# A change to a kernel

A Trainium2 kernel in Tile for eight cores. Each change is traced through the code before it is run; then its result is given, and at the end why.

## The inputs

From the reference program:

~~~python
kernel_name = 'mk_metaformer_d1_conv_nchw384_0df0a3'
~~~

The reference program's inputs, by name, type and shape, before any split over the cores:

~~~text
x: bfloat16 [8, 384, 32, 32]
L0_conv_qkv_w: bfloat16 [384, 1152]
L0_conv_qkv_b: bfloat16 [1152]
L0_conv_proj_w: bfloat16 [384, 384]
L0_conv_proj_b: bfloat16 [384]
L0_conv_mlp_w1: bfloat16 [2, 192]
L0_conv_mlp_b1: bfloat16 [192]
L0_conv_mlp_w2: bfloat16 [192, 8]
L0_conv_mlp_b2: bfloat16 [8]
L0_ffn_W1: bfloat16 [1536, 384]
L0_ffn_b1: bfloat16 [1536]
L0_ffn_W2: bfloat16 [384, 1536]
L0_ffn_b2: bfloat16 [384]
~~~

## The kernel

This version passes the check below. Parts that the changes do not touch are left out, as marked.

~~~python
from contextlib import ExitStack
import ml_dtypes
import numpy as np
import concourse.bass as bass
from concourse import mybir
from concourse.libnrt import PhysicalAddress, get_dma_mask_from_physical, logical_to_physical_core_id
F = mybir.dt.float32
B = mybir.dt.bfloat16
ACT = mybir.ActivationFunctionType
ALU = mybir.AluOpType
AX = mybir.AxisListType
ET = mybir.EngineType
LIM = 127.99999
SHIFT = 60.0
SC = 48.0 ** -0.5
def input_shard_spec():
    return {"x": (("core_a", "core_b", "hbm"), None, None, None)}
def fl(ap):
    return ap.rearrange("p a b -> p (a b)")
def _consts():
    u, cc = np.meshgrid(31.0 - np.arange(63), 31.0 - np.arange(64), indexing="ij")
    rel = np.stack([u.reshape(-1), cc.reshape(-1), np.full(4032, 31.0)]).astype(ml_dtypes.bfloat16)
    return rel
def _group_masks():
    p, m = np.arange(128)[:, None], np.arange(12)[None]
    row = m * 128 + p
    m1 = -np.stack([(row // 307 == g) / (307.0 * 384.0) for g in range(5)], 1)
    m2 = -np.stack([(row[:, :3] // 76 == g) / (76.0 * 1536.0) for g in range(5)], 1)
    return np.concatenate([m1.reshape(128, 60), m2.reshape(128, 15)], 1).astype(np.float32)
def kernel(tc, ins, outs):
# ... lines 31 to 35 left out
    W1, b1, W2, b2 = ins["L0_ffn_W1"], ins["L0_ffn_b1"], ins["L0_ffn_W2"], ins["L0_ffn_b2"]
    egrid = nc.dram_tensor("egrid", [8, 4032], B)
    bgrid = nc.dram_tensor("bgrid", [8, 4032], F)
# ... lines 39 to 43 left out
    with tc.sbuf_pool(name="c", bufs=1) as c, tc.sbuf_pool(name="w", bufs=2) as w, \
# ... lines 45 to 50 left out
        ones = c.tile([128, 128], B, name="ones")
        nc.vector.memset(ones[:], 1.0)
        warm = c.tile([128, 512], B, name="warm")
        nc.vector.memset(warm[:], 1.0)
        rel = ep.tile([128, 4032], B, name="rel")
        w1s = c.tile([128, 192], B, name="w1s")
        for g in range(2):
            nc.sync.dma_start(out=w1s[32 * g:32 * g + 2], in_=mw1[:, :])
            nc.sync.dma_start(out=w1s[32 * g + 2:32 * g + 3], in_=mb1[:].unsqueeze(0))
            nc.gpsimd.dma_start(out=rel[32 * g:32 * g + 3], in_=reld[:, :])
        xt = c.tile([128, 3, 1024], B, name="xt")
        xv = x[0].rearrange("(k p) h w -> p k (h w)", p=128)
# ... lines 63 to 65 left out
        idb = c.tile([128, 128], B, name="idb")
        nc.sync.dma_start(out=idb[:], in_=idbd[:, :])
        w2b = c.tile([128, 3, 8], B, name="w2b")
        nc.vector.memset(w2b[:], 0.0)
        wraw = c.tile([128, 3, 1152], B, name="wraw")
        nc.sync.dma_start(out=wraw[:], in_=qkv_w[:, :].rearrange("(k p) n -> p k n", p=128))
        nc.sync.dma_start(out=w2b[:, 0], in_=mw2[0:128, :])
        nc.sync.dma_start(out=w2b[0:64, 1], in_=mw2[128:192, :])
        nc.sync.dma_start(out=w2b[64:128, 2], in_=mw2[128:192, :])
        bqb = c.tile([128, 8], B, name="bqb")
        nc.vector.memset(bqb[:], 0.0)
        for hh in range(2):
            nc.sync.dma_start(
                out=bqb[hh * 64:hh * 64 + 48, 0:4],
                in_=qkv_b[0:384].rearrange("(j e d) -> e d j", e=2, d=48)[hh])
        idf = c.tile([128, 128], F, name="idf")
        nc.sync.dma_start(out=idf[:], in_=idd[:, :])
        w1t = c.tile([128, 3, 1536], B, name="w1t")
        nc.sync.dma_start_transpose(out=w1t[:], in_=W1[:, :])
        w2t = c.tile([128, 12, 384], B, name="w2t")
        nc.sync.dma_start_transpose(out=w2t[:], in_=W2[:, :])
        for hh in range(2):
            nc.sync.dma_start(
                out=bqb[hh * 64:hh * 64 + 48, 4:8],
                in_=qkv_b[768:1152].rearrange("(j e d) -> e d j", e=2, d=48)[hh])
        small = c.tile([128, 18], B, name="small")
        nc.sync.dma_start(out=small[:, 0:3], in_=proj_b[:].rearrange("(k p) -> p k", p=128))
        nc.sync.dma_start(out=small[:, 3:6], in_=b2[:].rearrange("(k p) -> p k", p=128))
        nc.sync.dma_start(out=small[:, 6:18], in_=b1[:].rearrange("(k p) -> p k", p=128))
        gmk = c.tile([128, 75], F, name="gmk")
        nc.sync.dma_start(out=gmk[:], in_=gmd[:, :])
        b2r = c.tile([1, 384], B, name="b2r")
        nc.sync.dma_start(out=b2r[:], in_=b2[:].unsqueeze(0))
        b1r = c.tile([1, 128], B, name="b1r")
        nc.sync.dma_start(out=b1r[:], in_=b1[1408:1536].unsqueeze(0))
        onesf = c.tile([128, 128], F, name="onesf")
        nc.vector.memset(onesf[:], 1.0)
        mhalf = c.tile([128, 4], F, name="mhalf")
        nc.vector.memset(mhalf[:], -0.5)
        w2f = c.tile([128, 3, 32], F, name="w2f")
        nc.vector.memset(w2f[:], 0.0)
        qT = [c.tile([128, 1024], B, name=f"qT{j}") for j in range(4)]
        kT = [c.tile([128, 1024], B, name=f"kT{j}") for j in range(4)]
        vs = [c.tile([128, 8, 2, 64], B, name=f"vs{j}") for j in range(4)]
        wqk = [c.tile([128, 3, 2, 2, 64], B, name=f"wqk{j}") for j in range(4)]
# ... lines 111 to 113 left out
        wp = c.tile([128, 4, 384], B, name="wp")
        nc.gpsimd.memset(wp[:], 0.0)
        xn = c.tile([128, 3, 1024], B, name="xn", tag="xn")
        hidA = ep.tile([128, 4, 1008], F, name="hidA")
        hidB = ep.tile([128, 2, 1008], F, name="hidB")
        def warmup(ap, n):
            for _ in range(n):
                nc.tensor.matmul(ap, lhsT=ones[:], rhs=warm[:], start=True, stop=True)
        def relmm(i, pre):
            ps = psS.tile([128, 2, 512], F, name="ps", tag="s")
            warmup(ps[:, 0], pre)
            for e in range(1 if i < 4 else 2):
                for m in range(2):
                    g = slice(32 * m, 32 * m + 3)
                    if i < 4:
                        o = i * 1008 + m * 504
                        nc.tensor.matmul(ps[:, m, 0:504], lhsT=w1s[g, 0:128], rhs=rel[g, o:o + 504],
                                         start=True, stop=True)
                    else:
                        o = (2 * e + i - 4) * 1008 + m * 504
                        nc.tensor.matmul(ps[64 * e:64 * e + 64, m, 0:504], lhsT=w1s[g, 128:192],
                                         rhs=rel[g, o:o + 504], start=True, stop=True, skip_group_check=True)
            dst = hidA[:, i] if i < 4 else hidB[:, i - 4]
            nc.scalar.activation(dst.rearrange("p (m f) -> p m f", m=2), ps[:, :, 0:504], ACT.Gelu, scale=1.0 / 31.0)
        gp = []
        def gridmm(kc):
            for m in range(2):
                for q in range(4):
                    hid = hidA[:, q] if kc == 0 else hidB[:, q % 2]
                    nc.tensor.matmul(gp[m][32 * q:32 * q + 32, 0:504], lhsT=w2f[:, 0 if kc == 0 else 1 + q // 2],
                                     rhs=hid[:, m * 504:m * 504 + 504],
                                     start=(kc == 0), stop=(kc == 1), skip_group_check=True)
        def ln_sq(src, n):
            sq = w.tile([128, 3, 512], B, name="sq", tag="sq")
            sl = slice(n * 512, (n + 1) * 512)
            nc.vector.tensor_tensor(sq[:], src[:, :, sl], src[:, :, sl], op=ALU.mult)
            return sq
        def ln_sum(src, n, sq, pool, tag):
            ps = pool.tile([128, 512], F, name="lns", tag=tag)
            for i in range(4):
                for k in range(3):
                    o = n * 512 + i * 128
                    nc.tensor.matmul(ps[:, i:i + 1], lhsT=src[:, k, o:o + 128], rhs=ones[:, 0:1],
                                     start=(k == 0), stop=(k == 2), skip_group_check=True)
            for i in range(4):
                for k in range(3):
                    nc.tensor.matmul(ps[:, 4 + i:5 + i], lhsT=sq[:, k, i * 128:(i + 1) * 128], rhs=ones[:, 0:1],
                                     start=(k == 0), stop=(k == 2), skip_group_check=True)
            return ps
        def ln_small(ps, eps):
            s8 = w.tile([128, 8], F, name="s8", tag="s8")
            nc.vector.tensor_scalar(s8[:], ps[:, 0:8], 1.0 / 384.0, None, op0=ALU.mult)
            hl = w.tile([128, 12], B, name="hl", tag="hl")
            m2 = w.tile([128, 4], F, name="m2", tag="m2")
            nc.vector.tensor_tensor(m2[:], s8[:, 0:4], s8[:, 0:4], op=ALU.mult)
            var = w.tile([128, 4], F, name="var", tag="var")
# ... lines 170 to 175 left out
        def bcol(ap):
            return ap.broadcast_to([128, 128])
        def ln_bm(hl, mb):
            for i in range(4):
                o = mb[:, i * 128:(i + 1) * 128]
                nc.tensor.matmul(o, lhsT=bcol(hl[:, i:i + 1]), rhs=idb[:], start=True, stop=False, skip_group_check=True)
                nc.tensor.matmul(o, lhsT=bcol(hl[:, 4 + i:5 + i]), rhs=idb[:], start=False, stop=True, skip_group_check=True)
        def ln_br(hl, rb):
            for i in range(4):
                nc.tensor.matmul(rb[:, i * 128:(i + 1) * 128], lhsT=bcol(hl[:, 8 + i:9 + i]), rhs=idb[:],
                                 start=True, stop=True, skip_group_check=True)
        def ln_d(src, n, mb):
            d = w.tile([128, 3, 512], B, name="d", tag="d")
            nc.vector.tensor_tensor(d[:], src[:, :, n * 512:(n + 1) * 512], mb.unsqueeze(1).broadcast_to([128, 3, 512]),
                                    op=ALU.subtract)
            return d
        def ln_r(rb, act):
            rs = w.tile([128, 512], B, name="rs", tag="rs")
            if act:
                nc.scalar.activation(rs[:], rb, ACT.Copy)
            else:
                nc.vector.tensor_copy(rs[:], rb)
            return rs
        def ln_m(dst, n, d, rs):
            nc.vector.tensor_tensor(dst[:, :, n * 512:(n + 1) * 512], d[:], rs[:].unsqueeze(1).broadcast_to([128, 3, 512]),
                                    op=ALU.mult)
        def wpad(j):
            for t in range(2):
                nc.gpsimd.tensor_copy(wqk[j][:, :, t, :, 0:48],
                                      wraw[:, :, t * 384 + j * 96:t * 384 + j * 96 + 96].rearrange("p k (e d) -> p k e d", e=2))
        def rev(n):
            hi = 1023 - n * 512
            lo = hi - 512
            return slice(hi, lo if lo >= 0 else None, -1)
        def qk_mm(j, t, n, ps):
            for k in range(3):
                nc.tensor.matmul(ps, lhsT=fl(wqk[j][:, k, t]), rhs=xn[:, k, n * 512:(n + 1) * 512],
                                 start=(k == 0), stop=(k == 2))
        wps = psM.tile([128, 512], F, name="wps", tag="mi")
        warmup(wps[:], 8)
        bqf = c.tile([128, 4], F, name="bqf")
# ... lines 217 to 228 left out
        mb0 = psS.tile([128, 2, 512], F, name="mb0", tag="s")
        warmup(mb0[:, 0], 2)
        ln_bm(hl0, mb0[:, 0])
        br0 = psM.tile([128, 512], F, name="br0", tag="mi")
# ... lines 233 to 239 left out
        gp.append(psV.tile([128, 512], F, name="gp0", tag="pv"))
        gp.append(psM.tile([128, 512], F, name="gp1", tag="mi"))
        gridmm(0)
        mb1 = psS.tile([128, 2, 512], F, name="mb1", tag="s")
        ln_bm(hl1, mb1[:, 0])
        br1 = psS.tile([128, 512], F, name="br1", tag="s")
# ... lines 246 to 250 left out
        kq0 = psS.tile([128, 2, 512], F, name="kq0", tag="s")
        warmup(kq0[:, 0], 1)
        qk_mm(0, 1, 0, kq0[:, 0])
        gm = c.tile([128, 2], F, name="gm")
# ... lines 255 to 258 left out
        tp = psS.tile([128, 2, 512], F, name="tp", tag="s")
        nc.tensor.transpose(tp[0:1, 0, 0:128], gm[:, 0:1], idf[:])
        kq0q = psS.tile([128, 512], F, name="kq0q", tag="s")
# ... lines 262 to 266 left out
        smf = c.tile([128, 18], F, name="smf")
# ... lines 268 to 276 left out
        E = [ea.tile([128, 2, 63, 32], B, name=f"E{j}") for j in range(4)]
        gr = c.tile([1, 32], F, name="gr")
        gz = c.tile([128, 1], F, name="gz")
        gr4 = c.tile([1, 4, 32], F, name="gr4")
        nbias = c.tile([128, 1], F, name="nbias")
        eg = c.tile([128, 2, 504], B, name="eg")
        def gmax():
            nc.vector.tensor_reduce(gr[:], tp[0:1, 0, 0:128].rearrange("p (q h) -> p h q", q=4), AX.X, ALU.max)
            nc.vector.tensor_copy(gr4[:], gr[:].unsqueeze(1).broadcast_to([1, 4, 32]))
            nc.tensor.matmul(tp[:, 1, 0:1], lhsT=fl(gr4[:]), rhs=onesf[0:1, 0:1], start=True, stop=True)
            nc.vector.tensor_scalar(nbias[:], tp[:, 1, 0:1], -1.0, SHIFT, op0=ALU.mult, op1=ALU.add)
            nc.vector.tensor_copy(gz[:], gp[1][:, 503:504])
            qk(0)
            qk(1)
        def egrid_exp():
            for m in range(2):
                nc.scalar.activation(eg[:, m], gp[m][:, 0:504], ACT.Exp, bias=nbias[:, 0:1])
            for q in range(4):
                (nc.sync if q % 2 else nc.gpsimd).dma_start(out=egrid[:, q * 1008:(q + 1) * 1008],
                                                            in_=fl(eg[32 * q:32 * q + 8]))
            for lo, hi in ((16, 32), (32, 60), (0, 16)):
                for e in range(2):
                    for a in range(4):
                        (nc.gpsimd if lo == 16 and e else nc.sync).dma_start(
                            out=E[0][32 * a:32 * a + 32, e, lo:hi],
                            in_=bass.AP(tensor=egrid, offset=e * 4032 + (a + lo) * 64,
                                        ap=[[1, 32], [64, hi - lo], [1, 32]]))
            for j in range(1, 4):
                for a in range(4):
                    nc.sync.dma_start(
                        out=E[j][32 * a:32 * a + 32].rearrange("p e r w -> p (e r) w")[:, 0:123],
                        in_=bass.AP(tensor=egrid, offset=2 * j * 4032 + a * 64, ap=[[1, 32], [64, 123], [1, 32]]))
        def kq1():
            ps = psS.tile([128, 2, 512], F, name="kq1", tag="s")
            qk_mm(0, 1, 1, ps[:, 0])
            qk_mm(0, 0, 1, ps[:, 1])
            nc.vector.tensor_copy(kT[0][:, 512:1024], ps[:, 0])
            nc.vector.tensor_scalar(qT[0][:, rev(1)], ps[:, 1], bqf[:, 0:1], None, op0=ALU.add)
        def mi_tile(pv):
            if pv:
                return psV.tile([128, 512], F, name="mip", tag="pv")
            return psM.tile([128, 512], F, name="mim", tag="mi")
        def q_proj(j, n, pv=False):
            ps = mi_tile(pv)
            qk_mm(j, 0, n, ps[:])
            if pv:
                return lambda: nc.scalar.activation(qT[j][:, rev(n)], ps[:], ACT.Identity, bias=bqf[:, j:j + 1])
            return lambda: nc.vector.tensor_scalar(qT[j][:, rev(n)], ps[:], bqf[:, j:j + 1], None, op0=ALU.add)
        def k_proj(j, n, pv=False):
            ps = mi_tile(pv)
            qk_mm(j, 1, n, ps[:])
            if pv:
                return lambda: nc.scalar.activation(kT[j][:, n * 512:(n + 1) * 512], ps[:], ACT.Copy)
            return lambda: nc.vector.tensor_copy(kT[j][:, n * 512:(n + 1) * 512], ps[:])
        vtile = []
        def v_proj(j, n, pv=False):
            ps = mi_tile(pv)
            for i in range(4):
                kt = 4 * n + i
                for k in range(3):
                    nc.tensor.matmul(ps[:, i * 96:(i + 1) * 96], lhsT=xn[:, k, kt * 128:(kt + 1) * 128],
                                     rhs=wraw[:, k, 768 + j * 96:864 + j * 96], start=(k == 0), stop=(k == 2),
                                     skip_group_check=True)
            vtile[:] = [ps]
            return lambda: nc.vector.tensor_copy(vs[j][:, 4 * n:4 * n + 4, :, 0:48],
                                                 ps[:, 0:384].rearrange("p (t e d) -> p t e d", t=4, e=2))
        oT = [c.tile([128, 1024], B, name=f"oT{j}") for j in range(4)]
        def norm_a(j, n, pv):
            ou = w.tile([128, 512], B, name="ou", tag=f"ou{(2 * j + n) % 2}")
            nc.vector.tensor_copy(ou[:], pv[:])
            return ou
        def norm_b(ou, mi=False, share=None, off=384):
            lp = mi_tile(not mi)[:, 0:8] if share is None else share[:, off:off + 8]
            for q in range(4):
                nc.tensor.matmul(lp[:, 2 * q:2 * q + 2], lhsT=ou[:, q * 128:(q + 1) * 128], rhs=sel[:],
                                 start=True, stop=True, skip_group_check=True)
            return lp
        def norm_c(lp):
            lr = w.tile([128, 8], F, name="lr", tag="lr")
            nc.vector.reciprocal(lr[:], lp)
            lb = w.tile([128, 8], B, name="lb", tag="lb")
            nc.vector.tensor_copy(lb[:], lr[:])
            return lb
        def norm_d(lb, mi=False, to=None):
            rb = mi_tile(not mi) if to is None else to
            for q in range(4):
                for hh in range(2):
                    nc.tensor.matmul(rb[64 * hh:64 * hh + 64, q * 128:(q + 1) * 128],
                                     lhsT=lb[:, 2 * q + hh:2 * q + hh + 1].broadcast_to([128, 64]), rhs=idb[:],
                                     start=True, stop=True, skip_group_check=True)
            return rb
        def norm_e(j, n, rb, ou):
            nc.vector.tensor_tensor(oT[j][:, rev(1 - n)], rb[:], ou[:], op=ALU.mult)
        nq = c.tile([128, 4, 2], F, name="nq")
        nqf = c.tile([128, 2], F, name="nqf")
        chk = c.tile([1, 8], F, name="chk")
        flag = c.tile([1, 1], mybir.dt.int32, name="flag")
        def norms_sq(j, i):
            sq = w.tile([128, 1024], B, name=f"nsq{i}", tag=f"nsq{i}")
            src = (qT, kT)[i][j]
            nc.vector.tensor_tensor(sq[:], src[:], src[:], op=ALU.mult)
            nsq[j, i] = sq
        def norms_mm(j, pv=False):
            ps = mi_tile(pv)
            for i, sq in enumerate([nsq.pop((a, b)) for a in (j, j + 1) for b in range(2)]):
                for b in range(8):
                    o = 16 * i + 2 * b
                    nc.tensor.matmul(ps[:, o:o + 2], lhsT=sq[:, b * 128:(b + 1) * 128], rhs=hsel[:],
                                     start=True, stop=True, skip_group_check=True)
            return lambda: nc.vector.tensor_reduce(
                nq[:, j:j + 2].rearrange("p j i -> p (j i)"), ps[:, 0:64].rearrange("p (i f) -> p i f", i=4), AX.X, ALU.max)
        nsq = {}
        def check_a(pv=False):
# ... lines 390 to 394 left out
            def ev():
                nc.vector.tensor_reduce(chk[:, 0:2], ps[0:1, 0:256].rearrange("p (i f) -> p i f", i=2), AX.X, ALU.max)
                dd = c.tile([1, 8], F, name="dd")
# ... lines 398 to 407 left out
            return ev
        def check_load():
            flagv.append(nc.values_load(flag[:], engines=(ET.PE, ET.Activation, ET.DVE, ET.Pool, ET.SP), min_val=0, max_val=1))
        flagv = []
        nm1 = c.tile([128, 5], F, name="nm1")
        nm2 = c.tile([128, 5], F, name="nm2")
        gms = c.tile([128, 75], F, name="gms")
        def bin_sums(pv=False):
            ps = mi_tile(pv)
            for m in range(12):
# ... lines 418 to 420 left out
            for m in range(3):
                for k in range(12):
                    nc.tensor.matmul(ps[:, 12 + m:13 + m], lhsT=w2t[:, k, m * 128:(m + 1) * 128], rhs=ones[:, 0:1],
                                     start=(k == 0), stop=(k == 11), skip_group_check=True)
            def ev():
                for o, n in ((0, 12), (12, 3)):
                    v = slice(5 * o, 5 * (o + n))
                    nc.vector.tensor_tensor(gms[:, v].rearrange("p (g m) -> p g m", g=5),
                                            gmk[:, v].rearrange("p (g m) -> p g m", g=5),
                                            ps[:, o:o + n].unsqueeze(1).broadcast_to([128, 5, n]), op=ALU.mult)
            return ev
        def bin_means(pv=False):
            ps = mi_tile(pv)
            nc.tensor.matmul(ps[:, 0:75], lhsT=onesf[:], rhs=gms[:], start=True, stop=True)
            def ev():
                nc.vector.tensor_reduce(nm1[:], ps[:, 0:60].rearrange("p (g m) -> p g m", g=5), AX.X, ALU.add)
                nc.vector.tensor_reduce(nm2[:], ps[:, 60:75].rearrange("p (g m) -> p g m", g=5), AX.X, ALU.add)
            return ev
        def bin_apply(wt, g, gs, nm):
            v = wt[:, :, g * gs:(g + 1) * gs]
            nc.scalar.activation(v, v, ACT.Sign, bias=nm[:, g:g + 1])
        def vbias(pv=False):
            ps = mi_tile(pv)
            for m in range(3):
                for j in range(4):
                    nc.tensor.matmul(ps[:, m:m + 1], lhsT=wp[:, j, m * 128:(m + 1) * 128], rhs=bqb[:, 4 + j:5 + j],
                                     start=(j == 0), stop=(j == 3), skip_group_check=True)
            def ev():
                nc.vector.tensor_copy(smf[:], small[:])
                nc.vector.tensor_tensor(pbf, pbf, ps[:, 0:3], op=ALU.add)
            return ev
        t = c.tile([128, 3, 1024], B, name="t")
        tn = c.tile([128, 3, 1024], B, name="tn", tag="xn")
        def proj(n, m):
            ps = psS.tile([128, 512], F, name="psp", tag="s")
            sl = slice(n * 512, (n + 1) * 512)
            nc.tensor.matmul(ps[:], lhsT=idb[:], rhs=xt[:, m, sl], start=True, stop=False)
            for j in range(4):
                nc.tensor.matmul(ps[:], lhsT=wp[:, j, m * 128:(m + 1) * 128], rhs=oT[j][:, sl],
                                 start=False, stop=(j == 3))
            nc.scalar.activation(t[:, m, sl], ps[:], ACT.Identity, bias=pbf[:, m:m + 1])
        def proj_sq(n, m):
            sl = slice(n * 512, (n + 1) * 512)
            if n not in sq2:
                sq2[n] = w.tile([128, 3, 512], B, name="sq", tag="sq")
            nc.vector.tensor_tensor(sq2[n][:, m], t[:, m, sl], t[:, m, sl], op=ALU.mult)
        l2, sq2 = {}, {}
        def ln2_a(n):
            st_ = ln_sum(t, n, sq2[n], psM, "mi")
            l2[n] = ln_small(st_, 1e-5)
        def ln2_b(n):
            mb = psS.tile([128, 2, 512], F, name="mb2", tag="s")
            ln_bm(l2[n], mb[:, 0])
            br = psV.tile([128, 512], F, name="br2", tag="pv")
            ln_br(l2[n], br[:])
            d = ln_d(t, n, mb[:, 0])
            rs = ln_r(br[:], True)
            ln_m(tn, n, d, rs)
        def exact_attention():
            Ef = [E[j][:].rearrange("p e r w -> p (e r w)").bitcast(F) for j in range(4)]
            relx = E[0][:].rearrange("p e r w -> p (e r w)")
            hA = Ef[1][:, 0:1008]
            bgs = Ef[1][:, 1008:2016].rearrange("p (m f) -> p m f", m=2)
            sb = Ef[0][:, 0:1024]
            pe_ = Ef[1][:, 0:1024]
            st_ = w.tile([128, 8], F, name="lr", tag="lr")
            gx = [psV.tile([128, 512], F, name="gx0", tag="pv"), psM.tile([128, 512], F, name="gx1", tag="mi")]
            nc.sync.dma_start(out=relx[0:3], in_=reld[:, :])
            for q in range(4):
                for half in range(2):
                    ch = 128 if half == 0 else 64
                    ps = psS.tile([128, 2, 512], F, name="psx", tag="s")
                    for m in range(2):
                        o = q * 1008 + m * 504
                        nc.tensor.matmul(ps[0:ch, m, 0:504], lhsT=w1s[0:3, half * 128:half * 128 + ch],
                                         rhs=relx[0:3, o:o + 504], start=True, stop=True)
                    nc.scalar.activation(hA[0:ch].rearrange("p (m f) -> p m f", m=2), ps[0:ch, :, 0:504], ACT.Gelu,
                                         scale=1.0 / 31.0)
                    for m in range(2):
                        nc.tensor.matmul(gx[m][32 * q:32 * q + 32, 0:504], lhsT=w2f[0:ch, half],
                                         rhs=hA[0:ch, m * 504:m * 504 + 504], start=(half == 0), stop=(half == 1),
                                         skip_group_check=True)
            for m in range(2):
                nc.vector.tensor_copy(bgs[:, m], gx[m][:, 0:504])
            for q in range(4):
                nc.sync.dma_start(out=bgrid[:, q * 1008:(q + 1) * 1008], in_=fl(bgs[32 * q:32 * q + 8]))
            nc.scalar.preload_act_table_set("natural_log_exp_and_others")
            for h in range(8):
                j, hh = h // 2, h % 2
                r = slice(64 * hh, 64 * hh + 64)
                bw = Ef[2 + h % 2][:, 0:1920].rearrange("p (r w) -> p r w", w=32)
                for a in range(4):
                    nc.sync.dma_start(out=bw[32 * a:32 * a + 32],
                                      in_=bass.AP(tensor=bgrid, offset=h * 4032 + a * 64, ap=[[1, 32], [64, 60], [1, 32]]))
                for qb in range(8):
                    ps = psS.tile([128, 2, 512], F, name="psx", tag="s")
                    for m in range(2):
                        nc.tensor.matmul(ps[:, m], lhsT=qT[j][r, qb * 128:(qb + 1) * 128],
                                         rhs=kT[j][r, m * 512:(m + 1) * 512], start=True, stop=True)
                    nc.vector.scalar_tensor_tensor(sb, in0=fl(ps[:]), scalar=SC, in1=fl(bw[:, 4 * qb:4 * qb + 32]),
                                                   op0=ALU.mult, op1=ALU.add)
                    nc.vector.tensor_reduce(st_[:, 0:1], sb, AX.X, ALU.max)
                    nc.vector.tensor_scalar(st_[:, 1:2], st_[:, 0:1], -1.0, None, op0=ALU.mult)
                    nc.scalar.activation(pe_, sb, ACT.Exp, bias=st_[:, 1:2])
                    nc.vector.tensor_reduce(st_[:, 2:3], pe_, AX.X, ALU.add)
                    nc.vector.reciprocal(st_[:, 3:4], st_[:, 2:3])
                    nc.vector.tensor_scalar(pe_, pe_, st_[:, 3:4], None, op0=ALU.mult)
                    pt_ = psS.tile([128, 2, 512], F, name="ptx", tag="s")
                    for kt in range(8):
                        nc.tensor.transpose(fl(pt_[:])[:, kt * 128:(kt + 1) * 128], pe_[:, kt * 128:(kt + 1) * 128], idf[:])
                    pb = ptp.tile([128, 2, 512], B, name="p")
                    nc.scalar.activation(fl(pb[:]), fl(pt_[:]), ACT.Copy)
                    po = psV.tile([128, 512], F, name="pox", tag="pv")
                    for kt in range(8):
                        nc.tensor.matmul(po[r, 0:128], lhsT=vs[j][:, kt, hh], rhs=fl(pb[:])[:, kt * 128:(kt + 1) * 128], start=(kt == 0), stop=(kt == 7))
                    hi = 1023 - 128 * qb
                    nc.vector.tensor_copy(oT[j][r, hi:(hi - 128 if hi >= 128 else None):-1], po[r, 0:128])
        units = [(j, n, kt) for j in range(4) for n in range(2) for kt in range(8)]
        N = len(units)
        C = N // 2
        fill, dve = {}, {}
        def at(step, f, *a):
            fill.setdefault(step, []).append((f, a))
        def dv(step, f, *a):
            dve.setdefault(step, []).append((f, a))
        at(0, bin_sums)
        at(1, bin_means)
# ... lines 548 to 555 left out
        at(5, vbias, True)
        queue = []
        for j in (2, 3):
            for dl, f, n in ((-1, q_proj, 0), (-1, k_proj, 0), (1 if j == 2 else 0, k_proj, 1), (2 if j == 2 else 0, q_proj, 1), (3, v_proj, 0), (5, v_proj, 1)):
                queue.append((8 * j + dl, 8 * j - 10, f, (j, n)))
        for j, cs in enumerate(((15, 14), (17, 16), (20, 19), (25, 24))):
            for i in range(2):
                dv(cs[i], norms_sq, j, i)
        queue.append((22, 18, norms_mm, (0,)))
        queue.append((26, 26, norms_mm, (2,)))
        queue.append((27, 27, check_a, ()))
        stile, ptile, pvt = {}, {}, {}
        def qk(i):
            j, n, kt = units[i]
            s = psS.tile([128, 2, 512], F, name="s", tag="s")
            qo = 512 * (1 - n)
            for hh in range(2):
                r = slice(64 * hh, 64 * hh + 64)
                nc.tensor.matmul(s[:, hh], lhsT=kT[j][r, kt * 128:(kt + 1) * 128], rhs=qT[j][r, qo:qo + 512],
                                 start=True, stop=True)
            stile[i] = s
        def soft(i):
            p = ptp.tile([128, 2, 512], B, name="p")
            nc.scalar.activation(p[:], stile.pop(i)[:], ACT.Exp, scale=SC)
            ptile[i] = p
        def mult(i):
            j, n, kt = units[i]
            p = ptile[i]
            ro = 4 * kt + 16 * (1 - n)
            ew = E[j][:, :, ro:ro + 16].rearrange("p e a b -> p e (a b)")
            (nc.gpsimd if i % 8 in ((0, 2, 5) if i >= 16 else (0, 4)) and i < N - 5 else nc.vector).tensor_tensor(p[:], p[:], ew, op=ALU.mult)
        def pvm(i):
            j, n, kt = units[i]
            if kt == 0 and (j, n) not in pvt:
                pvt[j, n] = psV.tile([128, 512], F, name="pv", tag="pv")
            pv = pvt[j, n]
            p = ptile.pop(i)
            for hh in range(2):
                nc.tensor.matmul(pv[64 * hh:64 * hh + 64, :], lhsT=vs[j][:, kt, hh], rhs=p[:, hh],
                                 start=(kt == 0), stop=(kt == 7), skip_group_check=True)
# ... lines 596 to 598 left out
        hsel = c.tile([128, 2], B, name="hsel")
# ... lines 600 to 602 left out
        sel = c.tile([128, 2], B, name="sel")
        nc.vector.tensor_copy(sel[:, 0:1], idf[:, 48:49])
        nc.vector.tensor_copy(sel[:, 1:2], idf[:, 112:113])
        MS = 3
        evs, normq, half = [], [], None
        nmul = npv = 0
        mulcy = {}
        cy = 0
        def norm1(j, n, ou, share=None):
            lp = norm_b(ou, True, share)
            return lambda: normq.append((cy + 1, norm2, (j, n, ou, norm_c(lp))))
        def norm2(j, n, ou, lb):
            rb = norm_d(lb, True)
            return lambda: norm_e(j, n, rb, ou)
        def pv_batch():
            nonlocal npv, half
            if npv < N - 8 and npv + 3 in mulcy and mulcy[npv + 3] < cy - 1 + (2 if cy >= C else 0):
                for i in range(npv, npv + 4):
                    pvm(i)
                npv += 4
                j, n, kt = units[npv - 1]
                if kt == 7 and (j, n) != (3, 0):
                    half = (j, n)
        while cy < C or npv < N - 8 or half or queue:
            if cy < C:
                if cy == 0:
                    egrid_exp()
                soft(2 * cy)
                soft(2 * cy + 1)
                if cy == 0:
                    kq1()
                if cy + 1 < C:
                    qk(2 * cy + 2)
                    qk(2 * cy + 3)
            crossed = half is not None
            if half:
                normq.append((cy + 1, norm1, half + (norm_a(*half, pvt.pop(half)),)))
                half = None
            for f in evs:
                f()
            evs = []
            for f, a in dve.pop(cy, []):
                f(*a)
            todo = list(range(nmul, min(N, 2 * cy, nmul + (3 if cy < 12 else 4)))) if cy >= MS else []
            for i in todo:
                mult(i)
                mulcy[i] = cy
            nmul += len(todo)
            if not crossed:
                pv_batch()
            for f, a in fill.pop(cy, []):
                evs.append(f(*a))
            if not evs:
                ready = sorted((q for q in queue if q[1] <= cy), key=lambda q: q[0])
                if normq and normq[0][0] <= cy < C - 1 and not (ready and ready[0][0] <= cy + 1):
                    _, f, a = normq.pop(0)
                    evs.append(f(*a))
                elif ready:
                    queue.remove(ready[0])
                    evs.append(ready[0][2](*ready[0][3]))
                    if normq and normq[0][0] <= cy and ready[0][2] is v_proj and normq[0][1] is norm1:
                        evs.insert(0, norm1(*normq.pop(0)[2], share=vtile[0]))
            if crossed:
                pv_batch()
            cy += 1
        for f in evs:
            f()
        left = [(a[0], a[1], a[2], a[3] if f is norm2 else None) for _, f, a in normq]
        check_load()
        ou0 = norm_a(3, 0, pvt.pop((3, 0)))
        for i in range(nmul, N):
            mult(i)
        for g in range(5):
            bin_apply(w1t, g, 307, nm1)
        sq2[0] = w.tile([128, 3, 512], B, name="sq", tag="sq")
        sq2[1] = w.tile([128, 3, 512], B, name="sq", tag="sq")
        def upto_ln2():
            proj(1, 0)
            ln2_a(0)
            proj(1, 1)
            ln2_b(0)
            proj(1, 2)
            for m in range(3):
                proj_sq(1, m)
        with tc.If(flagv[0] > 0) as cmp_:
            exact_attention()
            for m in range(3):
                proj(0, m)
                proj_sq(0, m)
            upto_ln2()
        with cmp_.Else():
            pvt[3, 1] = psM.tile([128, 512], F, name="pv31", tag="mi")
            for i in range(npv, npv + 4):
                pvm(i)
            left.append((3, 0, ou0, None))
            assert len(left) <= 3
            lps = psV.tile([128, 512], F, name="lps", tag="pv")
            lpa = [None if lb_ is not None else norm_b(o_, share=lps, off=8 * k) for k, (_, _, o_, lb_) in enumerate(left)]
            lba = [left[k][3] if lp_ is None else norm_c(lp_) for k, lp_ in enumerate(lpa)]
            for i in range(npv + 4, N - 2):
                pvm(i)
            for k, (j_, n_, o_, _) in enumerate(left):
                rbs = psS.tile([128, 512], F, name=f"rbs{k}", tag="s")
                norm_e(j_, n_, norm_d(lba[k], to=rbs), o_)
            for i in range(N - 2, N):
                pvm(i)
            ou = norm_a(3, 1, pvt.pop((3, 1)))
            proj(0, 0)
            lb = norm_c(norm_b(ou))
            proj(0, 1)
            proj_sq(0, 0)
            rb = norm_d(lb)
            norm_e(3, 1, rb, ou)
            proj(0, 2)
            proj_sq(0, 1)
            proj_sq(0, 2)
            upto_ln2()
        att.close()
        lt = st.enter_context(tc.sbuf_pool(name="late", bufs=1, reuse_waits="tile"))
        def gscale(mx, tp, tag):
            mx1 = c.tile([128, 1], F, name="mx1" + tag)
            nc.vector.tensor_reduce(mx1[:], mx[:], AX.X, ALU.max)
            nc.tensor.matmul(tp, lhsT=mx1[:, 0:1].broadcast_to([128, 128]), rhs=idf[:], start=True, stop=True)
            g = c.tile([128, 4], F, name="g" + tag)
            nc.vector.tensor_reduce(g[:, 0:1], tp, AX.X, ALU.max)
            nc.vector.tensor_scalar(g[:, 1:2], g[:, 0:1], 1e-5, 1.0 / 128.0, op0=ALU.add, op1=ALU.mult)
            nc.vector.reciprocal(g[:, 2:3], g[:, 1:2])
            return g[:, 2:3]
        y = lt.tile([128, 12, 1024], B, name="y")
        mx = c.tile([128, 24], F, name="mx")
        def ffn1(n, m, i):
            pool, tag = ((psS, "s"), (psS, "s"), (psS, "s"), (psV, "pv"))[i % 4 if i >= 4 else i % 3]
            sl = slice(n * 512, (n + 1) * 512)
            ps = pool.tile([128, 512], F, name="psf", tag=tag)
            last = i == 23
            if last:
                nc.scalar.preload_act_table_set("gelu_and_others")
                nc.tensor.matmul(ps[:], lhsT=b1r[0:1, :], rhs=warm[0:1, :], start=True, stop=False)
            for k in range(3):
                nc.tensor.matmul(ps[:], lhsT=w1t[:, k, m * 128:(m + 1) * 128], rhs=tn[:, k, sl],
                                 start=(k == 0 and not last), stop=(k == 2))
            if not last:
                nc.scalar.activation(y[:, m, sl], ps[:], ACT.Identity, bias=b1f[:, m:m + 1])
            nc.vector.tensor_reduce(mx[:, 12 * n + m:12 * n + m + 1], ps[:] if last else y[:, m, sl], AX.X, ALU.max, apply_absolute_value=True)
            if last:
                nc.scalar.activation(y[:, m, sl], ps[:], ACT.Copy)
        for m in range(4):
            ffn1(0, m, m)
            if m == 1:
                ln2_a(1)
            bin_apply(w2t, m, 76, nm2)
        ln2_b(1)
        ev57 = lt.tile([128, 3, 3072], B, name="ev57")
        def sends(cc, items):
            for arm in tc.SwitchCoreId([ET.Pool], n=512):
                r = arm.logical % 8
                def phys(q):
                    return logical_to_physical_core_id(arm.logical - r + q, arm.node_id_4, trn_type="TRN2")
                dst = phys(0)
                pa = PhysicalAddress.from_phys(dst)
                total = {}
                if all(q != r for q, *_ in items):
                    cc.wait_entry_barrier(synchronizes=[items[0][1]])
                for q, d_ap, s_ap, k in items:
                    mask = get_dma_mask_from_physical(phys(q), dst)
                    total.setdefault(k, [0, []])
                    total[k][0] += bin(mask).count("1")
                    total[k][1].append(d_ap)
                    if q == r:
                        cc.remote_dma(d_ap, s_ap, remote_sem=cc.sems[k], pid=pa.pnc, routing_id=pa.rid,
                                      dma_engine_mask=mask)
                if r == 0:
                    for k, (n, aps) in total.items():
                        cc.wait_inc(cc.sems[k], n, acquire=aps)
        ev = [lt.tile([128, 5, 512], B, name=f"ev{i}") for i in range(6)]
        cc = st.enter_context(tc.collective(replica_groups=[list(range(8))],
                                            shared_outs=[ev57[:]] + [e[:] for e in ev], sems=7))
        sends(cc, [(5 + r, ev57[:, r], fl(t[:]), 6) for r in range(3)])
        for k in tc.Switch({ET.SP: pid}, 8):
            if k == 0:
                for r in range(3):
                    nc.sync.dma_start(out=outs[0][5 + r].rearrange("(k p) h w -> p k (h w)", p=128),
                                      in_=ev57[:, r].rearrange("p (k f) -> p k f", k=3))
        for i in range(4, 24):
            ffn1(i // 12, i % 12, i)
            if i == 8:
                bin_apply(w2t, 4, 76, nm2)
        gt = psS.tile([128, 2, 512], F, name="gt", tag="s")
        accs = [psS.tile([128, 2, 512], F, name=f"acc{o}", tag="s") for o in range(2)]
        acc = [accs[0][:, 0], accs[0][:, 1], accs[1][:, 0], accs[1][:, 1],
               psV.tile([128, 512], F, name="acc2", tag="pv")[:], psM.tile([128, 512], F, name="acc3", tag="mi")[:]]
        warmup(acc[5], 4)
        s1 = gscale(mx, gt[:, 0, 0:128], "1")
        warmup(gt[:, 1], 8)
        for i in range(6):
            nc.tensor.matmul(acc[i], lhsT=b2r[0:1, (i // 2) * 128:(i // 2 + 1) * 128], rhs=warm[0:1, :], start=True, stop=False)
        def ffn2(m, o, n):
            nc.tensor.matmul(acc[2 * o + n], lhsT=w2t[:, m, o * 128:(o + 1) * 128], rhs=y[:, m, n * 512:(n + 1) * 512],
                             start=False, stop=(m == 11))
        for m in range(12):
            for sl in ((slice(0, 512), slice(512, 1024)) if m == 0 else (slice(0, 1024),)):
                nc.scalar.activation(y[:, m, sl], y[:, m, sl], ACT.Gelu, scale=s1)
                nc.vector.tensor_scalar(y[:, m, sl], y[:, m, sl], LIM, None, op0=ALU.min)
            if m < 6:
                for n in range(2):
                    for o in range(3):
                        ffn2(m, o, n)
        pieces = [(o, n) for o in range(3) for n in range(2)]
        z = [lt.tile([128, 512], F, name=f"z{i}") for i in range(6)]
        ob = [tn[:, o, n * 512:(n + 1) * 512] for o, n in pieces]
        mz = c.tile([128, 6], F, name="mz")
        def zev(i):
            nc.vector.tensor_reduce(mz[:, i:i + 1], acc[i], AX.X, ALU.max, apply_absolute_value=True)
            nc.scalar.activation(z[i][:], acc[i], ACT.Copy)
        for i, (o, n) in enumerate(pieces):
            for m in range(6, 12):
                ffn2(m, o, n)
            if i in (1, 3):
                zev(i - 1)
            if i in (1, 3, 4, 5):
                zev(i)
        s2 = gscale(mz, gt[:, 0, 128:256], "2")
        for i, (o, n) in enumerate(pieces):
            nc.vector.tensor_scalar(z[i][:], z[i][:], s2, LIM, op0=ALU.mult, op1=ALU.min)
            nc.vector.scalar_tensor_tensor(ob[i], in0=z[i][:], scalar=-LIM, in1=t[:, o, n * 512:(n + 1) * 512],
                                           op0=ALU.max, op1=ALU.add)
        for grp in ((0, 1), (2, 3), (4, 5)):
            sends(cc, [(r, ev[i][:, r], ob[i], i) for i in grp for r in range(5)])
        for k in tc.Switch({ET.SP: pid}, 8):
            if k == 0:
                for i, (o, n) in enumerate(pieces):
                    nc.sync.dma_start(
                        out=outs[0][0:5, o * 128:(o + 1) * 128].rearrange(
                            "r p h w -> p r (h w)")[:, :, n * 512:(n + 1) * 512],
                        in_=ev[i][:])
~~~

## The check

Each version is built for the chip and then run in the instruction-level simulator with its race detector on. The run must end, and the outputs must be finite and agree with the reference within bounds. A version can fail by a data race, a semaphore race, a deadlock, NaN or inf, wrong values, a read of memory that it has not written, or a refusal by the build. The simulator fills memory that was never written with NaN and refuses most reads of bytes that still belong to an earlier tile. Tile gives a tile its slot at its first write; tiles of one tag take their slots in the order in which the code first writes them, while other ready work may be reordered; a deadlock over slots is found when the kernel is built.

## Change 1, to the kernel above

~~~diff
--- before.py
+++ after.py
@@ -94,10 +94,12 @@
         nc.sync.dma_start(out=small[:, 6:18], in_=b1[:].rearrange("(k p) -> p k", p=128))
         gmk = c.tile([128, 75], F, name="gmk")
         nc.sync.dma_start(out=gmk[:], in_=gmd[:, :])
-        b2r = c.tile([1, 384], B, name="b2r")
-        nc.sync.dma_start(out=b2r[:], in_=b2[:].unsqueeze(0))
-        b1r = c.tile([1, 128], B, name="b1r")
-        nc.sync.dma_start(out=b1r[:], in_=b1[1408:1536].unsqueeze(0))
+        b2r = c.tile([128, 384], B, name="b2r")
+        nc.sync.dma_start(out=b2r[:], in_=b2[:].unsqueeze(0).broadcast_to([128, 384]))
+        b1r = c.tile([128, 128], B, name="b1r")
+        nc.sync.dma_start(out=b1r[:], in_=b1[1408:1536].unsqueeze(0).broadcast_to([128, 128]))
+        nc.gpsimd.tensor_scalar(b2r[:], b2r[:], 1.0 / 128.0, None, op0=ALU.mult)
+        nc.gpsimd.tensor_scalar(b1r[:], b1r[:], 1.0 / 128.0, None, op0=ALU.mult)
         onesf = c.tile([128, 128], F, name="onesf")
         nc.vector.memset(onesf[:], 1.0)
         mhalf = c.tile([128, 4], F, name="mhalf")
@@ -623,7 +625,7 @@
                 j, n, kt = units[npv - 1]
                 if kt == 7 and (j, n) != (3, 0):
                     half = (j, n)
-        while cy < C or npv < N - 8 or half or queue:
+        while cy < C:
             if cy < C:
                 if cy == 0:
                     egrid_exp()
@@ -665,58 +667,64 @@
             if crossed:
                 pv_batch()
             cy += 1
+        for i in range(nmul, N):
+            mult(i)
         for f in evs:
             f()
+        if half:
+            normq.append((cy, norm1, half + (norm_a(*half, pvt.pop(half)),)))
+        check_load()
         left = [(a[0], a[1], a[2], a[3] if f is norm2 else None) for _, f, a in normq]
-        check_load()
-        ou0 = norm_a(3, 0, pvt.pop((3, 0)))
-        for i in range(nmul, N):
-            mult(i)
+        assert len(left) <= 2 and N - 16 <= npv <= N - 8
         for g in range(5):
             bin_apply(w1t, g, 307, nm1)
-        sq2[0] = w.tile([128, 3, 512], B, name="sq", tag="sq")
-        sq2[1] = w.tile([128, 3, 512], B, name="sq", tag="sq")
-        def upto_ln2():
+        for n in range(2):
+            sq2[n] = w.tile([128, 3, 512], B, name="sq", tag="sq")
+        def rest():
             proj(1, 0)
-            ln2_a(0)
+            ln2_b(0)
             proj(1, 1)
-            ln2_b(0)
             proj(1, 2)
             for m in range(3):
                 proj_sq(1, m)
         with tc.If(flagv[0] > 0) as cmp_:
+            if (3, 0) in pvt:
+                norm_a(3, 0, pvt[3, 0])
             exact_attention()
             for m in range(3):
                 proj(0, m)
                 proj_sq(0, m)
-            upto_ln2()
+            ln2_a(0)
+            rest()
         with cmp_.Else():
+            for i in range(npv, N - 8):
+                pvm(i)
+            ou0 = norm_a(3, 0, pvt.pop((3, 0)))
             pvt[3, 1] = psM.tile([128, 512], F, name="pv31", tag="mi")
-            for i in range(npv, npv + 4):
-                pvm(i)
+            pvm(N - 8)
+            pvm(N - 7)
             left.append((3, 0, ou0, None))
-            assert len(left) <= 3
             lps = psV.tile([128, 512], F, name="lps", tag="pv")
             lpa = [None if lb_ is not None else norm_b(o_, share=lps, off=8 * k) for k, (_, _, o_, lb_) in enumerate(left)]
             lba = [left[k][3] if lp_ is None else norm_c(lp_) for k, lp_ in enumerate(lpa)]
-            for i in range(npv + 4, N - 2):
-                pvm(i)
+            pvm(N - 6)
+            pvm(N - 5)
             for k, (j_, n_, o_, _) in enumerate(left):
                 rbs = psS.tile([128, 512], F, name=f"rbs{k}", tag="s")
                 norm_e(j_, n_, norm_d(lba[k], to=rbs), o_)
-            for i in range(N - 2, N):
-                pvm(i)
-            ou = norm_a(3, 1, pvt.pop((3, 1)))
-            proj(0, 0)
-            lb = norm_c(norm_b(ou))
-            proj(0, 1)
-            proj_sq(0, 0)
-            rb = norm_d(lb)
+            pvm(N - 4)
+            pvm(N - 3)
+            for m in range(3):
+                proj(0, m)
+                if m == 0:
+                    pvm(N - 2)
+                    pvm(N - 1)
+                    ou = norm_a(3, 1, pvt.pop((3, 1)))
+                proj_sq(0, m)
+            ln2_a(0)
+            rb = norm_d(norm_c(norm_b(ou)))
             norm_e(3, 1, rb, ou)
-            proj(0, 2)
-            proj_sq(0, 1)
-            proj_sq(0, 2)
-            upto_ln2()
+            rest()
         att.close()
         lt = st.enter_context(tc.sbuf_pool(name="late", bufs=1, reuse_waits="tile"))
         def gscale(mx, tp, tag):
@@ -737,7 +745,7 @@
             last = i == 23
             if last:
                 nc.scalar.preload_act_table_set("gelu_and_others")
-                nc.tensor.matmul(ps[:], lhsT=b1r[0:1, :], rhs=warm[0:1, :], start=True, stop=False)
+                nc.tensor.matmul(ps[:], lhsT=b1r[:], rhs=warm[:], start=True, stop=False)
             for k in range(3):
                 nc.tensor.matmul(ps[:], lhsT=w1t[:, k, m * 128:(m + 1) * 128], rhs=tn[:, k, sl],
                                  start=(k == 0 and not last), stop=(k == 2))
@@ -774,7 +782,7 @@
                 if r == 0:
                     for k, (n, aps) in total.items():
                         cc.wait_inc(cc.sems[k], n, acquire=aps)
-        ev = [lt.tile([128, 5, 512], B, name=f"ev{i}") for i in range(6)]
+        ev = [lt.tile([128, 4, 512], B, name=f"ev{i}") for i in range(6)]
         cc = st.enter_context(tc.collective(replica_groups=[list(range(8))],
                                             shared_outs=[ev57[:]] + [e[:] for e in ev], sems=7))
         sends(cc, [(5 + r, ev57[:, r], fl(t[:]), 6) for r in range(3)])
@@ -791,11 +799,13 @@
         accs = [psS.tile([128, 2, 512], F, name=f"acc{o}", tag="s") for o in range(2)]
         acc = [accs[0][:, 0], accs[0][:, 1], accs[1][:, 0], accs[1][:, 1],
                psV.tile([128, 512], F, name="acc2", tag="pv")[:], psM.tile([128, 512], F, name="acc3", tag="mi")[:]]
-        warmup(acc[5], 4)
+        def bias2(i):
+            nc.tensor.matmul(acc[i], lhsT=b2r[:, (i // 2) * 128:(i // 2 + 1) * 128], rhs=warm[:], start=True, stop=False)
+        bias2(5)
         s1 = gscale(mx, gt[:, 0, 0:128], "1")
-        warmup(gt[:, 1], 8)
-        for i in range(6):
-            nc.tensor.matmul(acc[i], lhsT=b2r[0:1, (i // 2) * 128:(i // 2 + 1) * 128], rhs=warm[0:1, :], start=True, stop=False)
+        for i in range(5):
+            bias2(i)
+        warmup(gt[:, 1], 2)
         def ffn2(m, o, n):
             nc.tensor.matmul(acc[2 * o + n], lhsT=w2t[:, m, o * 128:(o + 1) * 128], rhs=y[:, m, n * 512:(n + 1) * 512],
                              start=False, stop=(m == 11))
@@ -827,11 +837,11 @@
             nc.vector.scalar_tensor_tensor(ob[i], in0=z[i][:], scalar=-LIM, in1=t[:, o, n * 512:(n + 1) * 512],
                                            op0=ALU.max, op1=ALU.add)
         for grp in ((0, 1), (2, 3), (4, 5)):
-            sends(cc, [(r, ev[i][:, r], ob[i], i) for i in grp for r in range(5)])
+            sends(cc, [(r, ev[i][:, r - 1], ob[i], i) for i in grp for r in range(1, 5)])
         for k in tc.Switch({ET.SP: pid}, 8):
             if k == 0:
-                for i, (o, n) in enumerate(pieces):
-                    nc.sync.dma_start(
-                        out=outs[0][0:5, o * 128:(o + 1) * 128].rearrange(
-                            "r p h w -> p r (h w)")[:, :, n * 512:(n + 1) * 512],
-                        in_=ev[i][:])
+                for own, i in ((1, 0), (1, 1), (0, 0), (1, 2), (0, 1), (1, 3), (1, 4), (0, 2), (1, 5), (0, 3), (0, 4), (0, 5)):
+                    o, n = pieces[i]
+                    rows = slice(0, 1) if own else slice(1, 5)
+                    dst = outs[0][rows, o * 128:(o + 1) * 128].rearrange("r p h w -> p r (h w)")[:, :, n * 512:(n + 1) * 512]
+                    nc.sync.dma_start(out=dst, in_=ob[i].unsqueeze(1) if own else ev[i][:])
~~~

### Trace

1. The diff in order.
 - `b2r`, `b1r`: one row becomes 128 rows, loaded by broadcast DMA and scaled by 1/128 on `nc.gpsimd`.
 - Main loop: the condition becomes `while cy < C`. The tail mults move ahead of the last `evs`, `if half:` is new, and `ou0` leaves the common path.
 - If arm: a `norm_a` of `pvt[3, 0]`, then `ln2_a(0)` and `rest()`.
 - Else arm: `norm_a(3, 0)` moves in. The order of `pvm`, `proj`, `ln2_a` and the (3,1) normalisation changes (tags `pv`, `mi`, `s`).
 - `ffn1` last tile and `bias2`: a K=128 product with `warm`. Warmups change in `acc[5]` and `gt`.
 - `ev`: 5 rows become 4. Senders are 1..4, and core 0 stores its own `ob`.

2. Bias rows. The DMA fills `b2r[128,384]` from `b2[:].unsqueeze(0).broadcast_to([128, 384])`, a source that repeats, which the Trainium skill's DMA page allows. The GpSimd op is SBUF to SBUF, bf16 and in place, with equal shapes. It follows the DMA by a tracked dependency. Scaling by 2^-7 is exact for ordinary bf16 values. `warm` is set to 1.0 over all 128 partitions and the printed lines never rewrite it. The product is therefore 128 · b/128 = b in each column. `b1r[:]` is [128,128] and the `b2r` slice is [128,128], so both are legal stationary operands. A [1,384] tile already reserved its bytes on every partition, so space does not grow. Closed.

3. Does `while cy < C` drop work? N=64, C=32. Mults begin at cy=3: nmul becomes 3, 6, 9, 12, 14, 16, and then 2·cy. A batch needs `mulcy[npv + 3] < cy - 1`. At cy=6 npv becomes 4 (`mulcy[3]`=4), at cy=7 it is 8, at cy=8 it is 12, at cy=10 it is 16. From there unit i is multiplied at (i+1)/2, so npv = 2·cy-4 at even cy: 28 at 16, 48 at 26, 52 at 28, 56 at 30. The loop thus reaches `N - 8` before cy=32. The half of (2,1) is set at 26 and taken at 27. (3,0) is excluded, so `half` is None at the end. `N - 16 <= npv <= N - 8` holds.

4. Is the queue empty by cy=32? If not, `check_a` would never write `flag`. Fill lines 548 to 555 are left out, but the passing schedule bounds this. `pvm(52)` at cy=30 reads `vs[3]` rows from `v_proj(3, 1)`, whose copy runs one trip after its matmuls. So that entry (key 29, the largest) left the queue by cy=29. If it left at 27 or later, everything ready with a lower key, `check_a` (27) and `norms_mm(2)` (26) included, left before it. If it left earlier, the remaining entries have slots from 26 to 30, ahead of normq work since their keys are ≤ cy+1. The queue is empty by then. The old loop therefore also stopped at cy=32, and the changed condition alters nothing.

5. The order of the last `evs`. At cy=31 no norm is taken (`cy < C - 1`) and the queue is empty, so `evs` is empty unless a hidden fill sits there. Moving the mults ahead of it is harmless. `len(left) <= 2` before adding (3,0) is the old `<= 3` after adding it. `if half:` does nothing.

6. PSUM slots entering the If. `acc` uses three two-bank `s` tiles, one `pv` and one `mi`, which is all eight banks. That implies three `s` slots and one each of `pv` and `mi`. Now `pvt[3, 0]` holds the only `pv` slot into both arms. If arm: `gx0` needs that slot. Does a reader free it there? `norm_a(3, 0, pvt[3, 0])` is the last read in that arm and precedes `exact_attention()`, so it supplies the local last access. Else arm: `ou0 = norm_a(3, 0, pvt.pop((3, 0)))` precedes `lps`. Each arm has its reader before its next `pv` tile. Whether the builder releases a tile separately per arm is not visible in the printed lines. This remains the largest uncertainty, with no failure shown.

7. `ou` tags. (3,0) uses `ou0`, (3,1) uses `ou1`, and each tag has two slots. If `left` holds (2,0) and (2,1), each tag carries one old tile and one new. The If arm's extra `ou` also fits as the second `ou0` tile. Nothing in the If arm waits on an Else read here.

8. Else arm, `mi` and `pv` rotation. `pv31` takes `mi`, and `pvm(56)` through `pvm(63)` are each called once: 56,57; 58,59; 60,61; 62,63. `norm_a(3, 1)` follows 63 and frees `mi`. Only then does `ln2_a(0)` take `mi`. `lps` is read by `norm_c`. Then `norm_b(ou)` takes `pv` through `mi_tile(True)`, `norm_c` reads it, `norm_d` takes `pv` again and `norm_e` frees it. `br2` in `rest()` comes after. No tile is requested ahead of its predecessor's reader. Closed.

9. Does `proj(0, m)` read `oT[3]` before it is written? `norm_e(j, n)` writes `oT[j][:, rev(1 - n)]`. For (3,0), `rev(1)` is columns 511..0; for (3,1), `rev(0)` is 1023..512. `proj(0, m)` reads 0:512, supplied by the `left` loop earlier. `proj(1, m)` reads 512:1024 and stands in `rest()`, after `norm_e(3, 1, rb, ou)`. Closed by those slices.

10. LayerNorm order. `ln2_a(0)` reads `t[:, :, 0:512]` and `sq2[0]`, written by three `proj(0, m)` and `proj_sq(0, m)` before it in both arms. `sq2[0]` is first written before `sq2[1]`, matching the two `sq` slots. `ln2_b(0)` uses `l2[0]` after it is set. ln_small is partly left out and unchanged.

11. `bias2`. `acc[5]` opens its group with `start=True` before `gscale` writes `gt` bank 0. Does that clear its bits? The Trainium skill's PSUM page limits a first matmul's clearing to its own bank and quadrants, and `acc[5]` is another bank. `acc[0..4]` are five further banks. Each gets one start, before `ffn2` adds with `start=False`. `gt` is first written before `accs`. `warmup(gt[:, 1], 2)` fills a bank nobody reads.

12. Gather counts. The items are r=1..4 into `ev[i][:, r - 1]`, indices 0..3 of 4. `total[k]` sums the masks of exactly these four senders, so `wait_inc` expects no increment from core 0. `acquire=aps` covers all four rows that the store reads. Core 0 now satisfies `all(q != r ...)` and calls `wait_entry_barrier` in each group, three more times after the first `sends`. Would a repeat hang? Cores 5 to 7 already call it in all three groups, and core 0 already called it in the first send. Repeats thus occur in a version that passes, though the call's inside is not printed. A small doubt stays.

13. Output. The own store has `rows = slice(0, 1)`, a destination of [128,1,512] and source `ob[i].unsqueeze(1)`. The others have `slice(1, 5)`, [128,4,512] from `ev[i][:]`. Row 0 is core 0's image, formerly `ev[:, 0]`. All twelve (own, i) pairs appear once. `ob[i]` is written by VectorE before the Switch and is tracked.

14. Weighing. No step shows a wrong value or an unordered access. The riskiest new access is `gx0` and `lps` taking the single `pv` slot while `pvt[3, 0]` lives into both arms. It is closed by a `norm_a` in each arm ahead of them. The doubts left are a slot deadlock at build, then core 0's repeated entry barrier. The forecast is that the version passes.

Verdict before the run: it passes the check (chance of passing: 70 in 100).

### Result

The version deadlocked.

~~~text
concourse.bass_interp.DeadlockException: Deadlock detected!
Tile gx0_1509 (needed by I-1516, InstMatmult from kernel.py::502) is waiting for a slot of tag 'pv' of pool 'pv' (bufs=1); all of that tag's slots are held by pv_1394.
If the tiles on a line above must be live at the same time, raise bufs= for their tag or give some of them another tag.
Core 0, ins I-1517, InstMatmult from kernel.py::502 deadlocked waiting for instruction I-1516, InstMatmult from kernel.py::502 to start in instruction I-1517
Core 0, ins I-1519, InstMatmult from kernel.py::497 deadlocked waiting for instruction I-1517, InstMatmult from kernel.py::502 to start in instruction I-1519
Core 0, ins I-1520, InstMatmult from kernel.py::497 deadlocked waiting for instruction I-1519, InstMatmult from kernel.py::497 to start in instruction I-1520
Core 0, ins I-1521, InstActivation from kernel.py::499 deadlocked waiting for instruction I-1520, InstMatmult from kernel.py::497 to complete in instruction I-1521
Core 0, ins I-1521, InstActivation from kernel.py::499 deadlocked waiting for instruction I-1517, InstMatmult from kernel.py::502 to complete in instruction I-1521
Core 0, ins I-1521, InstActivation from kernel.py::499 deadlocked waiting for instruction I-1519, InstMatmult from kernel.py::497 to complete in instruction I-1521
Core 0, ins I-1521, InstActivation from kernel.py::499 deadlocked waiting for instruction I-1516, InstMatmult from kernel.py::502 to complete in instruction I-1521
Core 0, ins I-1522, InstMatmult from kernel.py::502 deadlocked waiting for instruction I-1521, InstActivation from kernel.py::499 to complete in instruction I-1522
Core 0, ins I-1522, InstMatmult from kernel.py::502 deadlocked waiting for instruction I-1516, InstMatmult from kernel.py::502 to start in instruction I-1522
Core 0, ins I-1522, InstMatmult from kernel.py::502 deadlocked waiting for instruction I-1520, Ins
~~~

## Trying a fix

Step 6 of the trace named this fault as its open doubt. The message's `pv_1394` is `pvt[3, 0]`; `gx0_1509` wants the only slot of tag `pv`. The change let the Else arm read `pvt[3, 0]` too, so the If arm's own `norm_a` could not release it. One common reader before the If is needed.

~~~diff
--- before.py
+++ after.py
@@ -677,4 +677,7 @@
         left = [(a[0], a[1], a[2], a[3] if f is norm2 else None) for _, f, a in normq]
         assert len(left) <= 2 and N - 16 <= npv <= N - 8
+        for i in range(npv, N - 8):
+            pvm(i)
+        ou0 = norm_a(3, 0, pvt.pop((3, 0)))
         for g in range(5):
             bin_apply(w1t, g, 307, nm1)
@@ -689,6 +692,4 @@
                 proj_sq(1, m)
         with tc.If(flagv[0] > 0) as cmp_:
-            if (3, 0) in pvt:
-                norm_a(3, 0, pvt[3, 0])
             exact_attention()
             for m in range(3):
@@ -698,7 +699,4 @@
             rest()
         with cmp_.Else():
-            for i in range(npv, N - 8):
-                pvm(i)
-            ou0 = norm_a(3, 0, pvt.pop((3, 0)))
             pvt[3, 1] = psM.tile([128, 512], F, name="pv31", tag="mi")
             pvm(N - 8)
~~~

Every access to `pvt[3, 0]` now precedes the If, so `gx0` and `lps` both find the `pv` slot free. The moved loop is empty, since `npv` is already 56. `ou0` again crosses into the arms as in the passing kernel, and units 56 to 63 hold the same `p` tiles as there. A second fault may have been hidden, chiefly in core 0's repeated entry barriers or the reordered Else arm; neither shows one in the printed lines. Chance of passing: 82 in 100.

The patched version passed the check.

The run confirms that one evacuation ahead of `tc.If` clears the build's deadlock and that no second fault of this check stood behind it; the patched version was not run on a chip. It cures the fault, giving up only the move of the (3, 0) evacuation into the Else arm. "One common reader before the If is needed" is too strong: giving the new `pv` tiles of both arms another tag would also avoid the wait. The three tags already take all eight PSUM banks, so it would have to be an existing tag with a slot free there, such as `s`, and not a new one.

## Why change 1 failed

Tile gives a tile one release, after all its accessors in both arms. A reader in the first arm therefore ends nothing while the second arm still reads the tile, and what the first arm waits for cannot come from instructions ordered after it. The rule is Tile's way of freeing slots. In the passing kernel `ou0 = norm_a(3, 0, pvt.pop((3, 0)))` stood before the `tc.If`, so the slot was free in both arms.

On a chip. The build stops while the instructions are being ordered, so no program exists and nothing reaches a chip.

The trace in hindsight. Step 6 went wrong. It said the If arm's `norm_a(3, 0, pvt[3, 0])` "supplies the local last access", then noted that per-arm release was not visible, and went on with "no failure shown". Step 14 called the matter closed by a `norm_a` in each arm. The single slot that step 6 itself counted, with a reader printed in each arm, was enough to forecast the deadlock. Step 6 also misnames the `s` tiles: `acc` takes two of them and `gt` is the third, which leaves its total of eight banks as it was.

The doubt in step 12 about core 0's repeated `wait_entry_barrier` is no fault under this check: the patched version leaves those sends as the change wrote them, and it passes.

To carry over. When a change carries a live tile into both arms of a `tc.If`, list every accessor in both arms: neither arm may need a new tile of a tag all of whose slots are held by tiles that both arms touch. With one slot, one such tile is enough.
